# A change to a kernel

A Trainium2 kernel in raw Bass. Each change is traced through the code before it is run; then its result is given, and at the end why.

## The inputs

The reference program's inputs, by name, type and shape:

~~~text
L0_attn_x: float32 [2, 512, 256]
L0_attn_w_project: float32 [768, 256]
L0_attn_w_out: float32 [256, 256]
L0_ffn_router_w: float32 [8, 256]
L0_ffn_shared_gate: float32 [176, 256]
L0_ffn_shared_up: float32 [176, 256]
L0_ffn_shared_down: float32 [256, 176]
L0_ffn_w_gate: float32 [8, 176, 256]
L0_ffn_w_up: float32 [8, 176, 256]
L0_ffn_w_down: float32 [8, 256, 176]
L1_attn_q_kernel: float32 [256, 256]
L1_attn_k_kernel: float32 [256, 64]
L1_attn_v_kernel: float32 [256, 64]
L1_attn_out_kernel: float32 [256, 256]
L1_ffn_gate_w: float32 [8, 256]
L1_ffn_w_gate: float32 [8, 256, 176]
L1_ffn_w_up: float32 [8, 256, 176]
L1_ffn_w_down: float32 [8, 176, 256]
L1_ffn_shgate_w: float32 [256]
L1_ffn_shw_gate: float32 [256, 352]
L1_ffn_shw_up: float32 [256, 352]
L1_ffn_shw_down: float32 [352, 256]
L2_attn_w_aq: float32 [4, 4, 256, 128]
L2_attn_w_ak: float32 [4, 256, 128]
L2_attn_w_av: float32 [4, 256, 128]
L2_attn_w_ao: float32 [4, 4, 128, 256]
L2_ffn_W0: float32 [1024, 256]
L2_ffn_bias0: float32 [1024]
L2_ffn_W1: float32 [256, 1024]
L2_ffn_bias1: float32 [256]
L3_attn_W_K: float32 [16, 128, 256]
L3_attn_W_Q: float32 [16, 128, 256]
L3_attn_W_V: float32 [16, 128, 256]
L3_attn_W_O: float32 [256, 2048]
L3_ffn_W1: float32 [1024, 256]
L3_ffn_b1: float32 [1024]
L3_ffn_W2: float32 [256, 1024]
L3_ffn_b2: float32 [256]
~~~

## The kernel

This version passes the check below. Parts that the changes do not touch are left out, as marked.

~~~python
from contextlib import ExitStack
import numpy as np
import concourse.bass as bass
from concourse import mybir
F32 = mybir.dt.float32
BF16 = mybir.dt.bfloat16
F16 = mybir.dt.float16
ALU = mybir.AluOpType
ACT = mybir.ActivationFunctionType
AX = mybir.AxisListType
P = 128
B = 2
SEQ = 512
TOK = B * SEQ
D = 256
DC = D // P
NT = TOK // P
TPB = SEQ // P
HD = 16
NH = 16
GH = 4
NG = NH // GH
KV1 = 4
DH = 128
KV2 = 4
E = 8
IE = 176
HS0 = 176
HS1 = 352
NF = 1024
LN_EPS = 1e-5
RMS_EPS = 1e-6
MASKED = -1e30
BLK = 6
KQ = BLK * HD
QMAX = 7.0
ROUND = 1.5 * 2 ** 23
N_CONST = 12
def build(nc, W, out):
    ctx = ExitStack()
    with ctx:
        def sb(name, shape, dt=F32):
            return ctx.enter_context(nc.sbuf_tensor(name, shape, dt))
        def sem(name):
            return ctx.enter_context(nc.semaphore(name))
        X = sb("X", [P, NT, D])
        XN = sb("XN", [P, NT, D])
        XNT = sb("XNT", [P, DC, TOK])
# ... lines 49 to 51 left out
        PT = sb("PT", [P, 2, TPB, SEQ])
        R2 = sb("R2", [P, 8192])
        identf = sb("identf", [P, P])
        identb = sb("identb", [P, P], BF16)
# ... lines 56 to 79 left out
        PS = [ctx.enter_context(nc.psum_tensor(f"bank{i}", [P, 512], F32)) for i in range(8)]
# ... lines 81 to 83 left out
        S = R2[:, 4096:6144].rearrange("p (m d) -> p m d", m=NT)
# ... lines 85 to 87 left out
        OE = [R2[:, 7168 + 512 * b:7680 + 512 * b] for b in range(2)]
# ... lines 89 to 98 left out
        STK = [ptf[:, 1536 * i:1536 * i + 1536].bitcast(BF16).rearrange("p (h k e) -> p h k e", k=BLK, e=HD)
               for i in range(2)]
        RES = ptf[:, 3072:3584]
# ... lines 102 to 106 left out
        UM = TPB * GH
# ... lines 108 to 111 left out
        MT = [W1[:, 256 * b:256 * b + 256].bitcast(BF16)[0:3 * GH, :] for b in range(B)]
# ... lines 113 to 190 left out
        LN_PAIRS = NT // 2
        STACK_BANK = (2, 0)
        KEY_TILES = ((1, 3, 2, 0), (0, 1, 2, 3))
        SCORE_BANK = ((0, 1, 2, 1), (0, 1, 2, 3))
        KV2_STEPS = {0: ("q", 0), 3: ("k", 0), 4: ("v", 0), 5: ("q", 1), 6: ("k", 1), 7: ("v", 1)}
        KV_STEPS = {1: ("q", 0), 3: ("k", 0), 4: ("v", 0), 5: ("q", 1), 6: ("k", 1), 7: ("v", 1)}
        Q_STEPS = {3: ("q", 0), 7: ("q", 1)}
        TILES = B * TPB
        def head_plan(l):
            hb = 1 if l == 3 else NH // KV2
            kv = KV_STEPS if l == 3 else KV2_STEPS
            plan = [kv if h == hb - 1 else Q_STEPS for h in range(hb)]
            return hb, NH // hb, plan
        block = ctx.enter_context(nc.Block())
        @block.sync
        def _(sp):
# ... lines 207 to 209 left out
            for t, s in ((identf, "identf"), (identb, "identb"), (mask_qk, "mask_qk"), (mask_kq, "mask_kq"),
# ... lines 211 to 215 left out
                if s == "identf":
                    sp.dma_start(wqkv0, W["wqkv0"]).then_inc(ld["attn0"], 16)
                    sp.dma_start(wo0, W["wo0"]).then_inc(ld["attn0"], 16)
            assert n_const == N_CONST
            for t, s in ((sg0, "sg0"), (su0, "su0"), (sd0, "sd0")):
                sp.dma_start(t, W[s]).then_inc(ld["ffn0"], 16)
            def maxima_rows(g, b):
                sp.wait_ge(nm_sb, g * B + b + 1)
                for h in range(GH):
                    dst = qstk[KQ:KQ + 3, bass.ds(g * GH + h, 1), b * SEQ:(b + 1) * SEQ]
                    sp.dma_start(dst, MT[b][3 * h:3 * h + 3, :].unsqueeze(1)).then_inc(nm_row[b], 16)
# ... lines 227 to 237 left out
            for l in (2, 3):
                ca = corea[l - 2]
                wq, wk, wv = W[f"wq{l}"], W[f"wk{l}"], W[f"wv{l}"]
                hb, iters, plan = head_plan(l)
                sp.wait_ge(out_ps, NT * l)
                sp.dma_start(wqkv23[:, 0], wq[0]).then_inc(ca["wqk"], 16)
# ... lines 244 to 253 left out
                sp.dma_start(bout, W[f"bout{l}"]).then_inc(ld[f"ffn{l}"], 16)
                npj = sum(len(x) for x in plan)
                with sp.Fori(0, iters - 1) as i:
                    for h in range(hb):
                        last = h == hb - 1
                        sp.wait_ge(ca["pj_ps"], i * npj + 2 * h + (5 if last and hb == 1 else 6))
                        sp.dma_start(wqkv23[:, 0], wq[i * hb + h + 1]).then_inc(ca["wqk"], 16)
                        if last:
                            sp.dma_start(wqkv23[:, 1], wk[i + 1]).then_inc(ca["wqk"], 16)
                            if hb == 1:
                                sp.wait_ge(ca["pj_ps"], i * npj + 6)
                            sp.dma_start(wqkv23[:, 2], wv[i + 1]).then_inc(ca["wv"], 16)
                for h in range(hb - 1):
                    sp.wait_ge(ca["pj_ps"], (iters - 1) * npj + 2 * h + 6)
                    sp.dma_start(wqkv23[:, 0], wq[NH - hb + h + 1]).then_inc(ca["wqk"], 16)
            for m in range(NT):
# ... lines 270 to 273 left out
        def _(pool):
            steps = [0]
            def own(ins):
                steps[0] += 1
                ins.then_inc(pool_step, 1)
                pool.wait_ge(pool_step, steps[0])
# ... lines 280 to 286 left out
            def ln_rstd(l):
                pool.wait_ge(var_ready, l + 1)
                if l == 0:
                    pool.wait_ge(const_made, 3)
                own(pool.tensor_scalar(rstd[:, :], mv[:, :, 1], LN_EPS, None, ALU.add))
                pool.tensor_tensor(rstd[:, :], rstd[:, :], mhalf[:, 0:NT], ALU.pow).then_inc(rstd_ready, 1)
            def stack_part2(l, m, nq, nk):
                pool.wait_ge(res1, NT * l + m + 1)
                stk = STK[m % 2]
                res = RES[:, 0:(nq + nk) * HD].rearrange("p (h e) -> p h e", e=HD)
                k = res[:, nq:nq + nk].unsqueeze(2).broadcast_to([P, nk, 2, HD])
                pool.tensor_copy(stk[:, nq:nq + nk, 1:5:3, :], k).then_inc(part2, 1)
            def rotate_sin(m):
                pool.wait_ge(qk_scaled, m + 1)
                if m >= 2:
                    pool.wait_ge(rot_ready, m - 1)
                n, hf, v, c = NH + KV1, HD // 2, QK1[:, m, 0:320].rearrange("p (h e) -> p h e", e=HD), rot_c[m % 2]
                sin = rope1[:, 1, m % TPB, :].unsqueeze(1).broadcast_to([P, n, HD])
                pool.tensor_tensor(c[:, :, 0:hf], v[:, :, hf:], sin[:, :, 0:hf], ALU.mult)
                pool.tensor_tensor(c[:, :, hf:], v[:, :, 0:hf], sin[:, :, hf:], ALU.mult).then_inc(rot_sin, 1)
# ... lines 307 to 328 left out
            pool.wait_ge(coreb[0]["st_ps"], NG * B * GH * TPB)
            pool.tensor_copy(xb0, XNT[:, :, :]).then_inc(xb_ready, 1)
            ln_rstd(1)
            pool.wait_ge(ot_sb, 2)
# ... lines 333 to 345 left out
            ca = corea[0]
            hb, iters, plan = head_plan(2)
            def rope_add(n, dst):
                pool.wait_ge(ca["rope_a"], n + 1)
                pool.tensor_tensor(dst, ropet, ropeu, ALU.add).then_inc(ca["pj_used"], 1)
            def rope_body(i, last):
                k = 0
                npj = sum(1 for x in plan for s in x.values() if s[0] != "v")
                for h in range(hb):
                    for u in range(TILES):
                        ev = plan[h].get(u)
                        if ev and ev[0] != "v" and not (last and h == hb - 1):
                            rope_add(i * npj + 4 + k, (qs if ev[0] == "q" else ks)[ev[1]])
                            k += 1
            k = 0
# ... lines 361 to 364 left out
            with pool.Fori(0, iters - 1) as i:
                rope_body(i, False)
            rope_body(iters - 1, True)
            pool.wait_ge(ca["s_ps"], NH * TILES)
            pool.tensor_copy(x16, XNT[:, :, :]).then_inc(xb_ready, 1)
            ln_rstd(3)
            for k in range(2):
# ... lines 372 to 381 left out
        def _(pe):
            mm, tr = pe.matmul, pe.transpose
            def ln_transpose(l):
                if l == 0:
                    pe.wait_ge(ld["const"], 16 * N_CONST)
                for k in range(LN_PAIRS):
                    pe.wait_ge(xn_ready, NT * l + 2 * k + 2)
                    for m in range(2):
                        for c in range(DC):
                            ins = tr(PS[k][:, (m * DC + c) * P:(m * DC + c + 1) * P],
                                     XN[:, 2 * k + m, c * P:(c + 1) * P], identf[:, :])
                    ins.then_inc(xnt_ps, 1)
            def router(l, rw, n):
                pe.wait_ge(xnt_ready, LN_PAIRS * (l + 1))
                for m in range(NT):
                    for c in range(DC):
                        ins = mm(PS[7][:, m * 16:m * 16 + n], XNT[:, c, m * P:(m + 1) * P], rw[:, c, :],
                                 start=c == 0, stop=c == DC - 1)
                ins.then_inc(logit_ps, 1)
            def router_transpose(l, n):
                pe.wait_ge(comb_ready, l + 1)
                for m in range(NT):
                    ins = tr(PS[6][:, :].bitcast(BF16)[0:n, m * P:(m + 1) * P], comb[:, m, 0:n], identb[:, :])
                ins.then_inc(comb_ps, 1)
            def stack_transpose(l, m, nh):
                pe.wait_ge(stk_ready, NT * l + m + 1)
                if l == 1 and m == 0:
                    pe.wait_ge(qk_scaled, 3)
                for k in range((nh + 7) // 8):
                    if m >= 1:
                        if k < 2:
                            pe.wait_ge(stk_act, 2 * NT * l + 2 * (m - 1) + k + 1)
                        else:
                            pe.wait_ge(stk_dve, 2 * NT * l + ((nh + 7) // 8 - 2) * (m - 1) + k - 1)
                    for h in range(8 * k, min(nh, 8 * k + 8)):
                        ins = tr(PS[STACK_BANK[l] + k][:, :].bitcast(BF16)[0:KQ, (h % 8) * P:(h % 8 + 1) * P],
                                 STK[m % 2][:, h].rearrange("p k e -> p (k e)"), identb[:, :])
                    ins.then_inc(stk_ps, 1)
            def project01(l):
                nh = NH + (NH if l == 0 else KV1)
                pe.wait_ge(ld[f"attn{l}"], 32)
                if l == 0:
                    for m in range(NT):
                        if m >= 2:
                            pe.wait_ge(res1, m - 1)
                        for c in range(DC):
                            mm(PS[6 * (m % 2)][:, :], XNT[:, c, m * P:(m + 1) * P], wqkv0[:, c, 0:512],
                               start=c == 0, stop=c == DC - 1)
                        if m >= 2:
                            pe.wait_ge(v_stored, m - 1)
                        if m == 1:
                            pe.wait_ge(logit_sub, 1)
                        for c in range(DC):
                            ins = mm(PS[(1, 7)[m % 2]][:, 0:256], XNT[:, c, m * P:(m + 1) * P], wqkv0[:, c, 512:768],
                                     start=c == 0, stop=c == DC - 1)
                        ins.then_inc(qkv_ps, 1)
                        if m >= 1:
                            stack_transpose(0, m - 1, nh)
                    stack_transpose(0, NT - 1, nh)
                else:
                    pe.wait_ge(xnt_ready, 2 * LN_PAIRS)
                    for m in range(NT):
                        for c in range(DC):
                            ins = mm(PS[m][:, 0:384], XNT[:, c, m * P:(m + 1) * P], wqkv1[:, c, :],
                                     start=c == 0, stop=c == DC - 1)
                        ins.then_inc(qkv_ps, 1)
                    for m in range(NT):
                        stack_transpose(1, m, nh)
                        if m == NT - 3:
                            pe.wait_ge(qk_scaled, NT)
                            router(1, rw1, E + 1)
            def stk_copied(l):
                pe.wait_ge(stk_act, 2 * NT * (l + 1))
                pe.wait_ge(stk_dve, 2 * NT + NT * l)
            def max_scores(g, w, tiles):
                b, h = w // GH, w % GH
                for t in tiles:
                    pe.wait_ge(smax_used, g * (B * GH * TPB) + w * TPB + t + 1)
                    n = (t + 1) * P
                    dst = PS[(3, 7)[t % 2]]
                    mm(dst[:, 0:n], qstk[0:KQ, g * GH + h, b * SEQ + t * P:b * SEQ + (t + 1) * P],
                       kstk[0:KQ, g * GH + h, b * SEQ:b * SEQ + n], start=True, stop=False)
                    mm(dst[:, t * P:n], identb[:, :], mask_qk[:, :], start=False, stop=True).then_inc(smax_ps, 1)
            def turn_maxima(g, b):
                pe.wait_ge(nm_ready, g * B + b + 1)
                for t in range(TPB):
                    ins = tr(PS[0][:, :].bitcast(BF16)[0:3 * GH, t * P:(t + 1) * P],
                             nm3[b][:, t].rearrange("p h k -> p (h k)"), identb[:, :])
                ins.then_inc(nm_ps, 1)
            def attention01(l):
                cb = coreb[l]
                causal = l == 0
                rows = KQ + 3 if l == 0 else KQ
                cb_tiles = B * GH * TPB
                def scores(g, w):
                    b, h = w // GH % B, w % GH
                    if causal and h == 2 and b == 0:
                        pe.wait_ge(cb["pb_ready"], g * cb_tiles + w * TPB + TPB)
                        turn_maxima(g, 1)
                    elif causal and h == 2 and not (type(g) is int and g == NG - 1):
                        pe.wait_ge(cb["pb_ready"], g * cb_tiles + w * TPB + TPB)
                        turn_maxima(g + 1, 0)
                    if causal and h == 0:
                        pe.wait_ge(nm_row[b], 64 * (g + 1 + B))
                    for n, j in enumerate(KEY_TILES[l]):
                        pe.wait_ge(cb["pb_ready"], g * cb_tiles + w * TPB + max(n + 1, B * causal))
                        if causal and j == 0 and h == 2 and not (b == 1 and type(g) is int and g == NG - 1):
                            pe.wait_ge(nm_sb, g * B + b + 2)
                        q0 = j * P if causal else 0
                        kh = g * GH + h if l == 0 else g
                        dst = PS[SCORE_BANK[l][j]]
                        c0 = 0 if causal and j == 3 else q0
                        ins = mm(dst[:, c0:c0 + SEQ - q0], kstk[0:rows, kh, b * SEQ + j * P:b * SEQ + (j + 1) * P],
                                 qstk[0:rows, g * GH + h, b * SEQ + q0:(b + 1) * SEQ],
                                 start=True, stop=not causal)
                        if causal:
                            ins = mm(dst[:, c0:c0 + P], identb[:, :], mask_kq[:, :], start=False, stop=True)
                        ins.then_inc(cb["st_ps"], 1)
                def values(g, w):
                    b, h = w // GH, w % GH
                    if h == 0:
                        pe.wait_ge(cb["vs_ready"], g * B + b + 1)
                    pe.wait_ge(cb["pb_ready"], g * cb_tiles + (w + 1) * TPB + 4)
                    pe.wait_ge(cb["oe_ready"], g * B * GH + w + 1)
                    for j in range(TPB):
                        ins = mm(PS[4 + w % 2][32 * j:32 * j + 32, :], vs[b][:, j, h if l == 0 else 0, :],
                                 PT[:, w % 2, j, :], start=True, stop=True)
                    ins.then_inc(cb["pv_ps"], 1)
                def gather(g, w):
                    b, h = w // GH, w % GH
                    pe.wait_ge(cb["oe_ready"], g * B * GH + w + 1 + 2)
                    if h == 0:
                        pe.wait_ge(cb["otok_done"], g * B + b + 1 + causal)
                    for t in range(TPB):
                        n = 32 * (t + 1) if causal else P
                        ins = mm(PS[6 if causal else 6 + b][:, (t * GH + h) * 32:(t * GH + h + 1) * 32],
                                 OE[w % 2][0:n, t * P:(t + 1) * P], selj[0:n, :], start=True, stop=True)
                    ins.then_inc(cb["tk_ps"], 1)
                def body(g, last):
                    for w in range(B * GH):
                        if w + 1 < B * GH:
                            scores(g, w + 1)
                        elif not last:
                            scores(g + 1, 0)
                        maxima = causal and not last
                        if maxima:
                            max_scores(g + 1, w, (0, 1))
                        if w >= 1:
                            gather(g, w - 1)
                        if maxima:
                            max_scores(g + 1, w, (2,))
                        values(g, w)
                        if maxima:
                            max_scores(g + 1, w, (3,))
                    gather(g, B * GH - 1)
# ... lines 537 to 553 left out
                with pe.Fori(0, NG - 1) as g:
                    body(g, False)
                body(NG - 1, True)
            def turn_heads(l):
                pe.wait_ge(coreb[l]["otok_done"], NG * B + 2)
                for k in range(LN_PAIRS):
                    for m in range(2):
                        for c in range(DC):
                            ins = tr(PS[k][:, (m * DC + c) * P:(m * DC + c + 1) * P],
                                     O_tok[:, 2 * k + m, c * P:(c + 1) * P], identf[:, :])
                    ins.then_inc(ot_ps, 1)
                router_transpose(l, (E, 3 * E + 3)[l])
                pe.wait_ge(ot_sb, LN_PAIRS * (l + 1))
            def out_projection(l, heads, w, n):
# ... lines 568 to 570 left out
                for m in range(NT):
# ... lines 572 to 575 left out
                    for k in range(n):
                        ins = mm(PS[4 + m % 4][:, 0:D], heads[:, k, m * P:(m + 1) * P], w[:, k, :],
                                 start=k == 0, stop=k == n - 1)
                    ins.then_inc(out_ps, 1)
                pe.wait_ge(s_ready, NT * l + 6)
            def attention23(l):
                ca = corea[l - 2]
                hb, iters, plan = head_plan(l)
                nt = hb * TILES
                npj = sum(len(x) for x in plan)
                nqk = sum(1 for x in plan for s in x.values() if s[0] != "v")
                def project(kind, b, n, wn, ahead=0):
                    bank = PS[6 + n % 2] if ahead else PS[7]
                    pe.wait_ge(ca["wv" if kind == "v" else "wqk"], wn)
                    if ahead == 0 or n >= 1:
                        pe.wait_ge(ca["pj_used"], n + 1 - ahead)
                    if kind == "v":
                        for t in range(TPB):
                            for c in range(DC):
                                ins = mm(bank[:, t * P:(t + 1) * P],
                                         XNT[:, c, b * SEQ + t * P:b * SEQ + (t + 1) * P], wqkv23[:, 2, c, :],
                                         start=c == 0, stop=c == DC - 1)
                    else:
                        for c in range(DC):
                            ins = mm(bank[:, :], wqkv23[:, 0 if kind == "q" else 1, c, :],
                                     XNT[:, c, b * SEQ:(b + 1) * SEQ], start=c == 0, stop=c == DC - 1)
                    ins.then_inc(ca["pj_ps"], 1)
                def scores(n0, u, npjd):
                    b, t = u // TPB % B, u % TPB
                    pe.wait_ge(ca["pj_used"], npjd + 1)
                    pe.wait_ge(ca["e_ready"], n0 + u + 1)
                    n = (t + 1) * P
                    mm(PS[u % 4][:, 0:n], qs[b][:, t * P:n], ks[b][:, 0:n], start=True, stop=False)
                    mm(PS[u % 4][:, t * P:n], identb[:, :], mask_qk[:, :], start=False, stop=True)\
                        .then_inc(ca["s_ps"], 1)
                def turn(n0, u):
                    t = u % TPB
                    pe.wait_ge(ca["p_ready"], n0 + u + 1)
                    pe.wait_ge(ca["pt_sb"], n0 + u + 1)
                    for j in range(t + 1):
                        ins = tr(PS[4 + u % 2][:, j * P:(j + 1) * P], Pr[u % 4][:, j * P:(j + 1) * P], identf[:, :])
                    ins.then_inc(ca["pt_ps"], 1)
                def values(n0, u, unit):
                    b, slot = u // TPB % B, u // TPB % 2
                    pe.wait_ge(ca["pt_sb"], n0 + u + 1 + 2)
                    pe.wait_ge(ca["o_used"], unit + 1)
                    for j in range(TPB):
                        ins = mm(PS[6][:, j * P:SEQ], vv[b][:, j, :], PT[:, slot, j, j * P:SEQ],
                                 start=j == 0, stop=j == TPB - 1)
                    ins.then_inc(ca["o_ps"], 1)
                def body(i, last):
                    k = 0
                    for h in range(hb):
                        for v in range(TILES):
                            u = h * TILES + v
                            turn(i * nt, u)
                            nxt = u + 3
                            if nxt < nt or not last:
                                scores(i * nt, nxt, i * npj + need_of[nxt // TPB])
                            ev = plan[h].get(v)
                            if ev and not (last and h == hb - 1):
                                project(ev[0], ev[1], i * npj + 6 + k, w_of(i, h, ev[0]))
                                k += 1
                            if v % TPB == TPB - 1:
                                pe.wait_ge(ca["pj_used"], i * npj + (4 if u < TPB else 7))
                                values(i * nt, u, i * (hb * B) + u // TPB)
                def w_of(i, h, kind):
                    if kind == "v":
                        return i * 16 + 32
                    if l == 3:
                        return i * 32 + 64
                    return i * 80 + 32 + (16 * (h + 1) if h < hb - 1 else 80)
# ... lines 648 to 651 left out
                for h in range(hb):
                    ks_ = sorted(plan[h])
                    for v in ks_:
                        cnt += 1
                        kind, b = plan[h][v]
                        if kind == "q" and plan[h] is Q_STEPS or kind == "k":
                            need_of[(h + 1) * B + b] = cnt
                pe.sem_inc(ca["pt_ps"], 4)
# ... lines 660 to 669 left out
                with pe.Fori(0, iters - 1) as i:
                    body(i, False)
                body(iters - 1, True)
            def ffn01(l):
                f = ffn[l]
# ... lines 675 to 764 left out
        def _(act):
            fn = nc.scalar.activation
            def copy(dst, src):
                return nc.scalar.copy(dst, src)
            def ln_copy(l):
                for k in range(LN_PAIRS):
                    act.wait_ge(xnt_ps, LN_PAIRS * l + k + 1)
                    src = PS[k][:, :].rearrange("p (m c t) -> p c m t", m=2, c=DC)
                    dst = XNT[:, :, 2 * k * P:(2 * k + 2) * P].rearrange("p c (m t) -> p c m t", m=2)
                    copy(dst, src).then_inc(xnt_ready, 1)
            def router_act(l):
                act.wait_ge(logit_sub, l + 1)
                fn(rt[:, 1], rt[:, 0], ACT.Exp).then_inc(logit_exp, 1)
                if l == 1:
                    fn(sgf[:, 0, :], PS[7][:, 0:128].rearrange("p (m e) -> p m e", e=16)[:, :, E],
                       ACT.Sigmoid).then_inc(logit_exp, 1)
            def stack_copy(l, m):
                for k in range(2):
                    nb = 4 if l == 0 else 3
                    act.wait_ge(stk_ps, (4 * NT if l else 0) + nb * m + k + 1)
                    nq = 8 * k
                    dst = qstk[0:KQ, nq:nq + 8, m * P:(m + 1) * P]
                    src = PS[STACK_BANK[l] + k][:, :].bitcast(BF16)[0:KQ, :].rearrange("p (h t) -> p h t", h=8)
                    copy(dst, src).then_inc(stk_act, 1)
            def stack_part1(l, m, src, nq, nk):
                stk = STK[m % 2]
                if m >= 2:
                    nb = 4 if l == 0 else 3
                    act.wait_ge(stk_ps, (4 * NT if l else 0) + nb * (m - 1))
                v = src.rearrange("p (h e) -> p h e", e=HD)
                q = v[:, 0:nq].unsqueeze(2).broadcast_to([P, nq, 3, HD])
                k = v[:, nq:nq + nk].unsqueeze(2).broadcast_to([P, nk, 2, HD])
                copy(stk[:, 0:nq, 0:3, :], q)
                copy(stk[:, nq:nq + nk, 0:4:3, :], k)
                copy(stk[:, nq:nq + nk, 5, :], v[:, nq:nq + nk]).then_inc(part1, 1)
# ... lines 800 to 821 left out
                    def scale(m):
                        nc.scalar.mul(QK1[:, m, 0:256], PS[m][:, 0:256], small[:, 16 + m:17 + m])
                        nc.scalar.mul(QK1[:, m, 256:320], PS[m][:, 256:320], small[:, 24 + m:25 + m])\
                            .then_inc(qk_scaled, 1)
# ... lines 826 to 835 left out
            def comb_copy(l, n):
                act.wait_ge(comb_ps, l + 1)
                copy(combT[0:n, :], PS[6][:, :].bitcast(BF16)[0:n, :]).then_inc(comb_sb, 1)
            def attention01(l):
# ... lines 840 to 842 left out
                def copy_maxima(g, b):
                    act.wait_ge(nm_ps, g * B + b + 1 + 2)
                    act.wait_ge(nm_row[b], 64 * (g + B))
                    copy(MT[b], PS[0][:, :].bitcast(BF16)[0:3 * GH, 0:SEQ]).then_inc(nm_sb, 1)
                def body(g, last):
                    for w in range(B * GH):
                        if causal and w == 2:
                            copy_maxima(g, 1)
                        if causal and w == GH + 2 and not last:
                            copy_maxima(g + 1, 0)
                        act.wait_ge(cb["pv_ps"], g * (B * GH) + w + 1)
                        for n, j in enumerate(KEY_TILES[l]):
                            act.wait_ge(cb["st_ps"], g * (B * GH * TPB) + w * TPB + max(n + 1, B * causal))
                            q0 = j * P if causal else 0
                            c0 = 0 if causal and j == 3 else q0
                            fn(PT[:, w % 2, j, q0:SEQ], PS[SCORE_BANK[l][j]][:, c0:c0 + SEQ - q0], ACT.Exp,
                               scale=HD ** -0.5).then_inc(cb["pb_ready"], 1)
# ... lines 860 to 866 left out
            def turn_copy(l):
                for k in range(LN_PAIRS):
                    act.wait_ge(ot_ps, LN_PAIRS * l + k + 1)
                    src = PS[k][:, :].rearrange("p (m c t) -> p c m t", m=2, c=DC)
                    dst = OT01[:, :, 2 * k * P:(2 * k + 2) * P].rearrange("p c (m t) -> p c m t", m=2)
                    copy(dst, src).then_inc(ot_sb, 1)
            def out_copy(l):
                for m in range(NT):
                    act.wait_ge(out_ps, NT * l + m + 1)
                    copy(S[:, m, :], PS[4 + m % 4][:, 0:D]).then_inc(s_ready, 1)
            def attention23(l):
# ... lines 878 to 885 left out
                def exponent(n0, u):
                    act.wait_ge(ca["nm"], n0 + u + 1)
                    act.wait_ge(ca["pt_ps"], n0 + u + 1)
                    n = (u % TPB + 1) * P
                    fn(Pr[u % 4][:, 0:n], PS[u % 4][:, 0:n], ACT.Exp, bias=nm[:, u % 4:u % 4 + 1],
                       accum_out=esum[:, u % 4:u % 4 + 1]).then_inc(ca["e_ready"], 1)
                def store_pt(n0, u, unit):
                    t = u % TPB
                    act.wait_ge(ca["pt_ps"], n0 + u + 1 + 4)
                    if t == 0:
                        act.wait_ge(ca["o_ps"], unit + 1)
                    copy(PT[:, u // TPB % 2, 0:t + 1, t * P:(t + 1) * P],
                         PS[4 + u % 2][:, 0:(t + 1) * P].rearrange("p (j q) -> p j q", q=P))\
                        .then_inc(ca["pt_sb"], 1)
                def store_projection(kind, b, n, bank):
                    if kind == "v" or (kind == "q" and l == 3):
                        act.wait_ge(ca["pj_ps"], n + 1)
                        act.wait_ge(ca["pj_used"], n + 1)
                        if kind == "v":
                            copy(vv[b].rearrange("p j e -> p (j e)"), bank[:, :]).then_inc(ca["pj_used"], 1)
                        else:
                            nc.scalar.mul(qs[b], bank[:, :], DH ** -0.5).then_inc(ca["pj_used"], 1)
                def store_output(head, b, unit):
                    act.wait_ge(ca["o_ps"], unit + 1 + 2)
                    copy(OT23[:, head, b * SEQ:(b + 1) * SEQ], PS[6][:, :]).then_inc(ca["o_used"], 1)
                def body(i, first, last):
                    k = -1 if KV_STEPS[TILES - 1] and not first else 0
                    for h in range(hb):
                        for v in range(TILES):
                            u = h * TILES + v
                            if u + 2 < nt or not last:
                                exponent(i * nt, u + 2)
                            if v % TPB == 0 and not (first and u == 0):
                                head = i * hb + h if v else i * hb + h - 1
                                store_output(head, (v // TPB + 1) % B, i * (hb * B) + u // TPB - 1)
                            ev = plan[h].get(v - 1) if v else plan[h - 1].get(TILES - 1)
                            if ev and not (first and u == 0) and not (last and h == hb - 1 and v):
                                store_projection(ev[0], ev[1], i * npj + 6 + k, PS[7])
                                k += 1
                            store_pt(i * nt, u, i * (hb * B) + u // TPB)
# ... lines 926 to 1000 left out
        def _(dve):
            tt, ts, stt, cp = dve.tensor_tensor, dve.tensor_scalar, dve.scalar_tensor_tensor, dve.tensor_copy
            steps = [0]
            def own(ins):
                steps[0] += 1
                ins.then_inc(dve_step, 1)
                dve.wait_ge(dve_step, steps[0])
# ... lines 1008 to 1021 left out
            def over_e(x):
                return x.unsqueeze(2).broadcast_to([P, NT, E])
            def router(l):
                dve.wait_ge(logit_ps, l + 1)
                if l == 0:
                    dve.wait_ge(ld["const"], 16 * N_CONST)
                logits = PS[7][:, 0:128].rearrange("p (m e) -> p m e", e=16)[:, :, 0:E]
                own(dve.tensor_reduce(rs[:, 0, :], logits, AX.X, ALU.max))
                tt(rt[:, 0], logits, over_e(rs[:, 0, :]), ALU.subtract).then_inc(logit_sub, 1)
            def probabilities(l):
                dve.wait_ge(logit_exp, 1 if l == 0 else 3)
                own(dve.tensor_reduce(rs[:, 1, :], rt[:, 1], AX.X, ALU.add))
                own(dve.reciprocal(rs[:, 2, :], rs[:, 1, :]))
                own(tt(rt[:, 2], rt[:, 1], over_e(rs[:, 2, :]), ALU.mult))
            def largest(k):
                left = rt[:, 2] if k == 0 else rt[:, 6]
                dsc = desc[:, :].unsqueeze(1).broadcast_to([P, NT, E])
                own(dve.tensor_reduce(rs[:, 3, :], left, AX.X, ALU.max))
                own(tt(rt[:, 3], left, over_e(rs[:, 3, :]), ALU.is_equal))
                own(tt(rt[:, 3], rt[:, 3], dsc, ALU.mult))
                own(dve.tensor_reduce(rs[:, 4, :], rt[:, 3], AX.X, ALU.max))
                own(tt(rt[:, 4 + k], rt[:, 3], over_e(rs[:, 4, :]), ALU.is_equal))
                if k == 0:
                    own(ts(rt[:, 6], rt[:, 4], 2.0, None, ALU.mult))
                    own(tt(rt[:, 6], rt[:, 2], rt[:, 6], ALU.subtract))
            def combine_weights(l):
# ... lines 1048 to 1081 left out
            def stack_copy(l, m):
                nb = 4 if l == 0 else 3
                for k in range(2, nb):
                    dve.wait_ge(stk_ps, (4 * NT if l else 0) + nb * m + k + 1)
                    h0, n = 8 * (k - 2), 8 if l == 0 else KV1
                    cp(kstk[0:KQ, h0:h0 + n, m * P:(m + 1) * P],
                       PS[STACK_BANK[l] + k][:, :].bitcast(BF16)[0:KQ, 0:n * P].rearrange("p (h t) -> p h t", h=n))\
                        .then_inc(stk_dve, 1)
            def rotate(m):
                dve.wait_ge(qk_scaled, m + 1)
                v = QK1[:, m, 0:320].rearrange("p (h e) -> p h e", e=HD)
                cos = rope1[:, 0, m % TPB, :].unsqueeze(1).broadcast_to([P, NH + KV1, HD])
                tt(rot_a[m % 2], v, cos, ALU.mult).then_inc(rot_cos, 1)
                dve.wait_ge(rot_cos, m + 1)
                dve.wait_ge(rot_sin, m + 1)
                tt(v, rot_a[m % 2], rot_c[m % 2], ALU.add).then_inc(rot_ready, 1)
# ... lines 1098 to 1113 left out
            def row_maxima(g, w, tiles):
                b, h = w // GH, w % GH
                for t in tiles:
                    dve.wait_ge(smax_ps, g * (B * GH * TPB) + w * TPB + t + 1)
                    dve.tensor_reduce(nmx[b][:, t, h:h + 1], PS[(3, 7)[t % 2]][:, 0:(t + 1) * P], AX.X, ALU.max,
                                      negate=True).then_inc(smax_used, 1)
            def maxima_parts(g, b):
                unit = g * B + b
                dve.wait_ge(smax_used, unit * (GH * TPB) + GH * TPB + 2)
                dve.wait_ge(nm_ps, unit + 1)
                cp(nm3[b][:, :, :, 0], nmx[b]).then_inc(nm_step, 1)
                dve.wait_ge(nm_step, unit * 3 + 1)
                tt(nmr, nmx[b], nm3[b][:, :, :, 0], ALU.subtract).then_inc(nm_step, 1)
                dve.wait_ge(nm_step, unit * 3 + 2)
                cp(nm3[b][:, :, :, 1], nmr).then_inc(nm_step, 1)
                dve.wait_ge(nm_step, unit * 3 + 3)
                tt(nm3[b][:, :, :, 2], nmr, nm3[b][:, :, :, 1], ALU.subtract).then_inc(nm_ready, 1)
            def attention01(l):
# ... lines 1132 to 1135 left out
                def normalise(g, b):
                    dve.wait_ge(cb["tk_ps"], g * (B * GH) + (b + 1) * GH + 2)
                    tk = PS[6 if causal else 6 + b][:, :].rearrange("p (t h e) -> p t h e", t=TPB, e=32)
                    dve.reciprocal(den[:, :, :], tk[:, :, :, HD]).then_inc(cb["den"], 1)
                    dve.wait_ge(cb["den"], g * B + b + 1)
                    tt(O_tok[:, b * TPB:(b + 1) * TPB, bass.ds(g * (GH * HD), GH * HD)]
                       .rearrange("p t (h e) -> p t h e", e=HD),
                       tk[:, :, :, 0:HD], den[:, :, :].unsqueeze(3).broadcast_to([P, TPB, GH, HD]),
                       ALU.mult).then_inc(cb["otok_done"], 1)
                def body(g, last):
                    maxima = causal and not last
                    for w in range(B * GH):
                        if maxima:
                            row_maxima(g + 1, w, (0, 1))
                        if w == GH:
                            normalise(g, 0)
                        if maxima:
                            row_maxima(g + 1, w, (2, 3))
                        dve.wait_ge(cb["pv_ps"], g * (B * GH) + w + 1 + 2)
                        dve.wait_ge(cb["tk_ps"], g * (B * GH) + w + 1)
                        cp(OE[w % 2], PS[4 + w % 2][:, :]).then_inc(cb["oe_ready"], 1)
                        if maxima and w % GH == GH - 1:
                            maxima_parts(g + 1, w // GH)
                        if last and w == 0:
                            probabilities(l)
                        elif last and w in (1, 2):
                            largest(w - 1)
                        elif last and w == 4:
                            combine_weights(l)
                    normalise(g, 1)
                if causal:
                    dve.sem_inc(smax_used, 2)
                    for w in range(B * GH):
                        row_maxima(0, w, range(TPB))
                        if w % GH == GH - 1:
                            maxima_parts(0, w // GH)
                with dve.Fori(0, NG - 1) as g:
                    body(g, False)
                body(NG - 1, True)
            def attention23(l):
                ca = corea[l - 2]
                hb, iters, plan = head_plan(l)
                nt = hb * TILES
                npj = sum(len(x) for x in plan)
                nqk = sum(1 for x in plan for s in x.values() if s[0] != "v")
                if l == 2:
                    dve.wait_ge(ld["ffn2"], 64)
                def maximum(n0, u):
                    dve.wait_ge(ca["s_ps"], n0 + u + 1)
                    dve.tensor_reduce(nm[:, u % 4:u % 4 + 1], PS[u % 4][:, 0:(u % TPB + 1) * P], AX.X, ALU.max,
                                      negate=True).then_inc(ca["nm"], 1)
                def normalise(n0, u):
                    dve.wait_ge(ca["e_ready"], n0 + u + 1 + 4)
                    c = u % 4
                    dve.reciprocal(erec[:, c:c + 1], esum[:, c:c + 1]).then_inc(ca["rinv"], 1)
                    dve.wait_ge(ca["rinv"], n0 + u + 1)
                    p = Pr[c][:, 0:(u % TPB + 1) * P]
                    ts(p, p, erec[:, c:c + 1], None, ALU.mult).then_inc(ca["p_ready"], 1)
                def store_projection(kind, b, n, bank):
                    if l == 3 and kind == "k":
                        dve.wait_ge(ca["pj_ps"], n + 1)
                        dve.wait_ge(ca["pj_used"], n + 1)
                        cp(ks[b], bank[:, :]).then_inc(ca["pj_used"], 1)
                    elif l == 2 and kind != "v":
                        dve.wait_ge(ca["pj_ps"], n + 1)
                        dve.wait_ge(ca["pj_used"], n + 1)
                        x, hf = bank, DH // 2
                        tt(ropet, x[:, :], rope2[:, 0, :], ALU.mult)
                        tt(ropeu[0:hf, :], x[hf:, :], rope2[hf:, 1, :], ALU.mult)
                        tt(ropeu[hf:, :], x[0:hf, :], rope2[0:hf, 1, :], ALU.mult).then_inc(ca["rope_a"], 1)
                def body(i, last):
                    k = -1
                    for h in range(hb):
                        for v in range(TILES):
                            u = h * TILES + v
                            if u + 1 < nt or not last:
                                normalise(i * nt, u + 1)
                            ev = plan[h].get(v - 1) if v else plan[h - 1].get(TILES - 1)
                            if ev and not (last and h == hb - 1 and v):
                                store_projection(ev[0], ev[1], i * npj + 6 + k, PS[7])
                                k += 1
                            if u + 3 < nt or not last:
                                maximum(i * nt, u + 3)
                assert KV_STEPS[TILES - 1][0] == "v"
                k = 0
                for b in range(B):
                    for kind in "qkv":
                        store_projection(kind, b, k, PS[6 + k % 2])
                        k += 1
                    if b == 0:
                        for u in range(3):
                            maximum(0, u)
                normalise(0, 0)
                with dve.Fori(0, iters - 1) as i:
                    body(i, False)
                body(iters - 1, True)
            def ffn01(l):
                f = ffn[l]
                nm_ = 13 if l == 0 else 14
                nc_ = 11 if l == 0 else 14
                dve.sem_inc(f["h"], 2)
                dve.sem_inc(f["xup"], 2)
                if l == 0:
                    dve.sem_inc(f["f"], 2)
                with dve.Fori(0, B) as b:
                    for m in range(nm_):
                        i = m % 2
                        dve.wait_ge(f["act"], b * nm_ + m + 1)
                        if m < nc_:
                            r = P if l == 0 else HID1[m][1]
                            h = he0[:, m, :] if l == 0 else h1[0:r, m, :]
                            tt(prod01[i][0:r, :], act01[i][0:r, :], PS[2 + i][0:r, :], ALU.mult).then_inc(f["prod"], 1)
                            dve.wait_ge(f["prod"], b * nc_ + m + 1)
                            tt(h, prod01[i][0:r, :], PS[4 + i][0:r, :], ALU.mult).then_inc(f["h"], 1)
                        else:
                            r = SH0[m - 11][1]
                            tt(hs0[0:r, m - 11, :], act01[i][0:r, :], PS[2 + i][0:r, :], ALU.mult).then_inc(f["h"], 1)
                    def update(t):
                        dve.wait_ge(f["g" if l == 0 else "f"], b * TPB + t + 1 + (0 if l == 0 else 2))
                        tile = (b * TPB + t)
                        tt(gpost[t % 2], gpost[t % 2], S[:, tile, :], ALU.mult).then_inc(f["mul"], 1)
                        dve.wait_ge(f["mul"], b * TPB + t + 1)
                        tt(X[:, tile, :], X[:, tile, :], gpost[t % 2], ALU.add).then_inc(f["xup"], 1)
                    for t in range(TPB):
                        if l == 0:
                            dve.wait_ge(f["y_ps"], b * TPB + t + 1)
                            tt(fpost[t % 2], PS[6 + t % 2][:, 0:D], XN[:, b * TPB + t, :], ALU.add).then_inc(f["f"], 1)
                            if t >= 1:
                                update(t - 1)
# ... lines 1265 to 1269 left out
            def ffn23(l):
# ... lines 1271 to 1281 left out
                else:
                    ternarise()
                    x = XNT[:, :, :].rearrange("p c t -> p (c t)")
                    p = xp3.rearrange("p s c t -> p s (c t)")
                    own(cp(p[:, 0], x))
# ... lines 1287 to 1305 left out
                    def update(t):
                        tile = b * TPB + t
                        dve.wait_ge(f["g"], tile + 1)
                        tt(gpost[t % 2], gpost[t % 2], S[:, tile, :], ALU.mult).then_inc(f["mul"], 1)
                        dve.wait_ge(f["mul"], tile + 1)
                        tt(X[:, tile, :], X[:, tile, :], gpost[t % 2], ALU.add).then_inc(f["xup"], 1)
# ... lines 1312 to 1325 left out
            def ternarise():
                dve.wait_ge(ld["ffn3"], 48)
                for k, w in enumerate((wa, wb)):
                    dve.tensor_reduce(small[:, 32 + k:33 + k], w, AX.X, ALU.max,
                                      apply_absolute_value=True).then_inc(abs_max, 1)
                for k, (w, t) in enumerate(((wa, tern[:, 0:2048]), (wb, tern[:, 2048:4096]))):
                    dve.wait_ge(abs_all, k + 1)
                    delta, ndelta = small[:, 36 + k:37 + k], small[:, 38 + k:39 + k]
                    own(ts(delta, small[:, 34 + k:35 + k], 0.05, None, ALU.mult))
                    own(ts(ndelta, small[:, 34 + k:35 + k], -0.05, None, ALU.mult))
                    own(ts(absw, w, ndelta, None, ALU.is_lt))
                    own(stt(out=t, in0=w, scalar=delta, in1=absw, op0=ALU.is_gt, op1=ALU.subtract))
                    own(stt(out=absw, in0=w, scalar=1.0, in1=t, op0=ALU.mult, op1=ALU.mult,
# ... lines 1339 to 1342 left out
                dve.wait_ge(tern_all, 1)
                own(ts(small[:, 50:52], small[:, 46:48], 1.0, None, ALU.max))
                own(dve.reciprocal(small[:, 52:54], small[:, 50:52]))
                own(tt(small[:, 48:50], small[:, 44:46], small[:, 52:54], ALU.mult))
            def finish():
                f = ffn[3]
                def gate(k, m):
                    dve.wait_ge(f["g"], k + 1)
                    own(tt(y3[:, m, :], y3[:, m, :], S[:, m, :], ALU.mult))
                    tt(X[:, m, :], X[:, m, :], y3[:, m, :], ALU.add).then_inc(fin, 1)
                dve.wait_ge(f["f"], NT + 2)
                dve.tensor_reduce(small[:, 56:57], y3.rearrange("p m d -> p (m d)"), AX.X, ALU.max,
                                  apply_absolute_value=True).then_inc(q_max, 1)
                dve.wait_ge(q_all, 1)
                own(ts(small[:, 58:59], small[:, 57:58], 1.0 / QMAX, 1e-8, ALU.mult, ALU.add))
# ... lines 1358 to 1381 left out
def tile_k(w):
    w = np.asarray(w)
    return np.ascontiguousarray(w.reshape(-1, P, w.shape[-1]).transpose(1, 0, 2))
def flat(w):
    return np.ascontiguousarray(w.reshape(w.shape[0], -1))
def shape_tables():
    bf = np.dtype("bfloat16")
    t = {"identf": np.eye(P, dtype=np.float32), "identb": np.eye(P).astype(bf)}
    later = np.triu(np.ones((P, P)), 1) * MASKED
    t["mask_qk"] = later.astype(bf)
    t["mask_kq"] = np.ascontiguousarray(later.T).astype(bf)
    t["selj"] = np.tile(np.eye(32, dtype=np.float32), (4, 1))
    owner = np.arange(E * IE) // IE
    one = (owner[None] == np.arange(E)[:, None]).astype(np.float32)
    s = np.zeros((3 * E + 3, E * IE + HS1), np.float32)
    for k in range(3):
# ... lines 1398 to 1400 left out
    inv = 1.0 / 10000.0 ** (np.arange(0, HD, 2, dtype=np.float32) / HD)
    ang = (np.arange(SEQ, dtype=np.float32)[:, None] * inv[None].astype(np.float32)).astype(np.float32)
    cos = np.concatenate([np.cos(ang), np.cos(ang)], 1)
    sin = np.concatenate([-np.sin(ang), np.sin(ang)], 1)
    t["rope1"] = np.ascontiguousarray(np.stack([cos, sin]).reshape(2, TPB, P, HD).transpose(2, 0, 1, 3)).astype(np.float32)
    hf = DH // 2
    fr = np.power(np.float32(10000.0), -np.arange(hf, dtype=np.float32) / hf).astype(np.float32)
    ang = (np.arange(SEQ, dtype=np.float32)[:, None] * fr[None]).astype(np.float32).T
    c = DH ** -0.25
    t["rope2"] = np.ascontiguousarray(np.stack([np.concatenate([np.cos(ang), np.cos(ang)], 0) * c,
                                                np.concatenate([np.sin(ang), -np.sin(ang)], 0) * c], 1)).astype(np.float32)
    t["desc"] = np.tile((E - np.arange(E)).astype(np.float32), (P, 1))
    return t
def kernel(**inputs):
# ... lines 1415 to 1431 left out
    a["wo1"] = tile_k(g["L1_attn_out_kernel"])
    a["rw1"] = tile_k(np.concatenate([g["L1_ffn_gate_w"], g["L1_ffn_shgate_w"][None]]).T)
    a["eg1"] = tile_k(np.concatenate([g["L1_ffn_w_gate"].transpose(1, 0, 2).reshape(D, E * IE), g["L1_ffn_shw_gate"]], 1))
    a["eu1"] = tile_k(np.concatenate([g["L1_ffn_w_up"].transpose(1, 0, 2).reshape(D, E * IE), g["L1_ffn_shw_up"]], 1))
    dn = np.concatenate([g["L1_ffn_w_down"].reshape(E * IE, D), g["L1_ffn_shw_down"]])
    a["ed1"] = tile_k(np.concatenate([dn, np.zeros((14 * P - dn.shape[0], D), dn.dtype)]))
    def heads(w):
        w = w.reshape(-1, DC, P, DH)
        return np.ascontiguousarray(w.transpose(0, 2, 1, 3))
# ... lines 1441 to 1452 left out
    w = {k: nc.dram_tensor(f"in_{k}", v.shape, mybir.dt.from_np(v.dtype), kind="ExternalInput").ap() for k, v in a.items()}
    out = nc.dram_tensor("out", (NT, P, D), F32, kind="ExternalOutput").ap()
# ... lines 1455 to 1458 left out
~~~

## The check

Each version is built for the chip and then run in the instruction-level simulator with its race detector on. The run must end, and the outputs must be finite and agree with the reference within bounds. A version can fail by a data race, a semaphore race, a deadlock, NaN or inf, wrong values, a read of memory that it has not written, or a refusal by the build. The simulator fills memory that was never written with NaN and refuses most reads of bytes that still belong to an earlier tile.

## Change 1, to the kernel above

~~~diff
--- before.py
+++ after.py
@@ -447,9 +447,14 @@
                         ins.then_inc(qkv_ps, 1)
                     for m in range(NT):
                         stack_transpose(1, m, nh)
+                        if m >= 4:
+                            keep_busy(8, 6)
                         if m == NT - 3:
                             pe.wait_ge(qk_scaled, NT)
                             router(1, rw1, E + 1)
+            def keep_busy(n, bank):
+                for _ in range(n):
+                    mm(PS[bank][:, :], identb[:, :], XNT[:, :, :].rearrange('p c t -> p (c t)').bitcast(BF16)[:, 0:512], start=True, stop=True)
             def stk_copied(l):
                 pe.wait_ge(stk_act, 2 * NT * (l + 1))
                 pe.wait_ge(stk_dve, 2 * NT + NT * l)
~~~

### Trace

1. The first hunk adds `keep_busy(8, 6)` in the `l == 1` branch of `project01`, after `stack_transpose(1, m, nh)` for `m >= 4`. It touches PSUM bank 6. The second hunk defines `keep_busy`. Each call issues `n` matmuls into `PS[bank][:, :]`, stationary `identb`, moving the first 512 BF16 elements per partition of a bitcast of `XNT`, with `start=True, stop=True`. There is no increment and no wait, and no allocation changes.

2. Trips: at m = 0..3 nothing is added. At m = 4, 5, 6 and 7 there are eight matmuls each, 32 in all. At m = 5 they stand before `pe.wait_ge(qk_scaled, NT)` and `router`, and at m = 6 and 7 after them. `keep_busy` is a local function defined before `project01` is called, so the name resolves. No semaphore count changes, so every later threshold keeps its meaning.

3. Shapes: `XNT` is `[128, 2, 1024]` F32, so `p (c t)` gives 2048 F32, or 4096 BF16 elements. The slice 0:512 covers bytes 0..1023, which is `XNT[:, 0, 0:256]`. The output is `[128, 512]` F32, exactly one 2 KiB bank. Both operands are BF16 in SBUF and the output is in PSUM, so the placement is legal for TensorE.

4. Are those `XNT` bytes written and ordered? The branch begins with `pe.wait_ge(xnt_ready, 2 * LN_PAIRS)`, after all layer-1 `ln_copy` increments. The bytes are written. `identb` is among the constants waited for at `l == 0` by `16 * N_CONST`. The printed writer of `XNT` is `ln_copy`, already waited for, and Pool's `xb0` copy only reads it, so no printed write competes with the read.

5. Who else holds bank 6? The m = 6 projection writes `PS[6][:, 0:384]`. ScalarE's `scale(6)` reads columns 0:320, and the V columns 320:384 have a reader that is not printed. The first `keep_busy` overwrites the bank. Is that read finished? The PE has waited `stk_ready >= NT + 5` and, for k = 0 and 1, `stk_act >= 2*NT + 7` and `+ 8`. Those show tile 4's stack built and tile 3's copied, not literally `qk_scaled >= 7`. The explicit wait for all eight scales comes only after tile 5.

6. Could ScalarE's program order close it? `stack_part1` and `scale` are both on ScalarE, and the Trainium skill states a strict FIFO there. If `scale(6)` precedes the work that yields tile 4's stack, the read is ordered. The wait `qk_scaled, 3` at m = 0 fits scales running ahead of stacks. The loop that fixes the lead lies in left-out lines, as does the V reader, so this race is possible and not established.

7. Bank 6 against its later users: layer 1 stacks use banks 0, 1 and 2, because `STACK_BANK[1] = 0` and nh = 20 gives three groups. The router uses bank 7. The `gather` matmuls for b = 0 write 4 × 4 × 32 = 512 columns on 128 partitions with `start=True` before `normalise` reads them. `router_transpose` writes partitions 0:n and `comb_copy` reads only 0:n. The new contents therefore never reach an output by value. These writers are on the same PE queue, where matmuls finish in program order.

8. What numbers do the matmuls handle? A bitcast does not convert. In the BF16 view each F32 word becomes two elements: its high half, a sane truncated value, and its low half, 16 mantissa bits. A low half whose bits 14..7 are all ones is a BF16 NaN or infinity. `XNT` holds layer-normalised F32 values transposed through `identf`, so its low halves are essentially arbitrary.

9. Count: 512 elements per partition hold 256 low halves, giving 128 × 256 = 32768 in all. With eight exponent bits, about one in 256 is all ones, roughly 128 elements, nearly all NaN. Does the identity contain this? No: output column n sums `identb[k, i] * rhs[k, n]` over k, and 0 × NaN is NaN, so one bad element spoils all 128 partitions of its column. Of 256 odd columns, each has about 128/256 chance of a bad element, so about 100 columns of bank 6 become NaN at m = 4.

10. Step 7 shows these NaNs are overwritten before any printed read. An output comparison alone would not see them. A check that watches intermediate values would meet them at the first `keep_busy` matmul, on every schedule.

11. Weighing: the semaphores and shapes hold. The race on bank 6 against `scale(6)` or the V reader depends on hidden order. The non-finite product of bit-cast F32 mantissas comes from the printed line on every schedule, with NaN turning up on the way rather than in `out`. The forecast is NaN at the first added matmuls of m = 4. The main doubts are whether dead intermediate NaNs are tolerated, and the unclosed bank 6 order.

Verdict before the run: it produces NaN or inf (chance of passing: 30 in 100).

### Result

The version produced NaN or inf.

~~~text
NonfiniteError: XNT has 111 nan elements, 0.16937255859375%
~~~

## Trying a fix

Steps 8 and 9 found it: `128 * 512 = 65536` moving elements, of which 111, or 0.169%, are NaN, all low mantissa halves. Only finite BF16 elements may be streamed. Steps 5 and 6 leave bank 6 unproved; bank 3 is drained earlier, so the call moves there behind a wait.

~~~diff
--- before.py
+++ after.py
@@ -449,5 +449,6 @@
                         stack_transpose(1, m, nh)
                         if m >= 4:
-                            keep_busy(8, 6)
+                            pe.wait_ge(qk_scaled, 5)
+                            keep_busy(8, 3)
                         if m == NT - 3:
                             pe.wait_ge(qk_scaled, NT)
@@ -455,5 +456,5 @@
             def keep_busy(n, bank):
                 for _ in range(n):
-                    mm(PS[bank][:, :], identb[:, :], XNT[:, :, :].rearrange('p c t -> p (c t)').bitcast(BF16)[:, 0:512], start=True, stop=True)
+                    mm(PS[bank][:, :], identb[:, :], XNT[:, :, :].rearrange('p c t -> p (c t)').bitcast(BF16)[:, 1:1024:2], start=True, stop=True)
             def stk_copied(l):
                 pe.wait_ge(stk_act, 2 * NT * (l + 1))
~~~

`1:1024:2` selects 512 high halves, each a finite truncated value, so the shape stays and the NaNs go. Five scales are already needed before tile 4 is rotated, so the wait should not deadlock. It orders `scale(3)`. The V reader of bank 3 is not printed; stacks overwrite all of bank 1 after three scales, so the same lead likely covers bank 3. That reader is the remaining doubt. Chance of passing: 85 in 100.

The patched version passed the check.

The pass confirms that finite moving elements cure the fault. The strided slice, the move to bank 3 and the added wait were tested only together, so the last two are not proven; use of bank 6 is given up. The choice of bank 3 guesses at left-out V reads. "stacks overwrite all of bank 1" is false: they write `0:KQ`, 96 of 128 partitions. The patched version was not run on a chip.

## Why change 1 failed

A bitcast reinterprets bytes and converts nothing, so the lower half of a finite F32 word can be a BF16 NaN. The message and the code together show that the check refuses such an operand. Before the change, the printed uses of `XNT` read it as F32.

For the NaN alone, only the checker objects as far as the printed code shows: later printed users overwrite bank 6 before reading, and the Trainium skill's page "PSUM — Partial Sum Buffer" says `first_mm` overwrites. Users in left-out lines remain unseen.

The trace in hindsight. The forecast of NaN was right, and steps 8 and 9 decided it. Step 11 weighs the non-finite product; what the message reports is the operand, `XNT`. The first run shows that a NaN operand is refused even where its product is dead; it does not test a dead NaN in PSUM alone.

Three details are false. Step 1 speaks of a second hunk, but the diff has one. Step 9 gives each column a 128/256 chance of a bad element, but that is the expected count; the chance is about 0.39, which is what yields its figure of about 100 columns. Step 9 also places the bad elements in the odd columns: the high halves are at the odd indices, which the patch selects with `1:1024:2`, so the low halves fall in the even columns.

Steps 5 and 6 rested on left-out lines for the V reader and the order of `scale(6)`. That question about bank 6 stays open, because the patched version puts the added matmuls in bank 3.

To carry over. When a matmul reads a bit-cast view of live data, check what each narrower element decodes to: the low halves of F32 words can be BF16 NaN, and this checker rejects them even when the result is never used.
